# A change to a kernel

A Trainium2 kernel in Tile for eight cores. Each change is traced through the code before it is run; then its result is given, and at the end why.

## The inputs

From the reference program:

~~~python
kernel_name = 'mk_prb_d1_jaxref_r4_9e46e3'
_drawn_inputs = setup_float32
def setup_float32(seed: int=0):
    np.random.seed(seed)
    _w = jnp.asarray
    def _L0_attn_setup():
        import jax, jax.numpy as jnp
        import numpy as np
        B, T, D, H = (2, 512, 256, 16)
        key = jax.random.key(0)
        k0, k1, k2, k3 = jax.random.split(key, 4)
        s = 0.02
        return {'x': jax.random.normal(k0, (B, T, D), dtype=jnp.float32), 'Wqkv': jax.random.normal(k1, (3 * D, D), dtype=jnp.float32) * s, 'Wout': jax.random.normal(k2, (D, D), dtype=jnp.float32) * s, 'bout': jax.random.normal(k3, (D,), dtype=jnp.float32) * s}
    _L0_attn_in = _L0_attn_setup()
    def _L0_ffn_setup():
        import jax, jax.numpy as jnp
        import numpy as np
        BLOCK = 16
        _GRID = jnp.array([0.0, 0.5, 1.0, 1.5, 2.0, 3.0, 4.0, 6.0], dtype=jnp.float32)
        _MID = jnp.array([0.25, 0.75, 1.25, 1.75, 2.5, 3.5, 5.0], dtype=jnp.float32)
        def fp4_quant_dequant(x):
            shape = x.shape
            xb = x.reshape(shape[:-1] + (shape[-1] // BLOCK, BLOCK))
            scale = jnp.max(jnp.abs(xb), axis=-1, keepdims=True) / 6.0
            scale = jnp.maximum(scale, jnp.float32(1e-12))
            xn = xb / scale
            idx = jnp.searchsorted(_MID, jnp.abs(xn))
            q = _GRID[idx] * jnp.sign(xn) * scale
            return q.reshape(shape)
        def fp4_linear(x, w):
            xq = fp4_quant_dequant(x)
            wq = fp4_quant_dequant(w)
            return jnp.einsum('bsk,nk->bsn', xq, wq)
        key = jax.random.key(0)
        k1, k2, k3, k4 = jax.random.split(key, 4)
        H, I = (256, 704)
        x = jax.random.normal(k1, (4, 1024, H), dtype=jnp.float32)
        w_gate = jax.random.normal(k2, (I, H), dtype=jnp.float32) * 0.02
        w_up = jax.random.normal(k3, (I, H), dtype=jnp.float32) * 0.02
        w_down = jax.random.normal(k4, (H, I), dtype=jnp.float32) * 0.02
        return {'x': x, 'w_gate': w_gate, 'w_up': w_up, 'w_down': w_down}
    _L0_ffn_in = _L0_ffn_setup()
    _d = {'L0_attn_x': _L0_attn_in['x'], 'L0_attn_Wqkv': _L0_attn_in['Wqkv'], 'L0_attn_Wout': _L0_attn_in['Wout'], 'L0_attn_bout': _L0_attn_in['bout'], 'L0_ffn_w_gate': _L0_ffn_in['w_gate'], 'L0_ffn_w_up': _L0_ffn_in['w_up'], 'L0_ffn_w_down': _L0_ffn_in['w_down']}
    _x0 = _d['L0_attn_x']
    _d['L0_attn_x'] = jax.random.normal(jax.random.fold_in(jax.random.key(0), 1), (4, 2048, 256), dtype=_x0.dtype)
    del _x0
    return _d
def setup_float32(seed=0):
    import zlib
    import numpy as np
    out = dict(_drawn_inputs(seed))
    spreads = {}
    factors = {'L0_attn_Wqkv': 8.0,
     'L0_attn_Wout': 8.0,
     'L0_attn_bout': 62.08,
     'L0_ffn_w_gate': 8.0,
     'L0_ffn_w_up': 8.0,
     'L0_ffn_w_down': 8.0}
    for name, (base, spread) in spreads.items():
        noise = np.random.default_rng([zlib.crc32(name.encode()), seed]).standard_normal(out[name].shape)
        drawn = base * np.exp(spread * noise) if base else spread * noise
        out[name] = jnp.asarray(drawn.astype(out[name].dtype))
    for name, factor in factors.items():
        out[name] = (out[name] * factor).astype(out[name].dtype)
    return out
def setup_inputs():
    return {k: jnp.asarray(v).astype(jnp.bfloat16) for k, v in setup_float32(0).items()}
~~~

## The kernel

This version passes the check below.

~~~python
import concourse.bass as bass
import concourse.tile as tile
from concourse import mybir
F32 = mybir.dt.float32
BF16 = mybir.dt.bfloat16
F16 = mybir.dt.float16
I32 = mybir.dt.int32
ACT = mybir.ActivationFunctionType
ALU = mybir.AluOpType
AX = mybir.AxisListType
ENG = mybir.EngineType
BIG = -1.0e30
ONES = 65536.0
EPS = 2.0**-84
FLOOR = 2.0**-100
TWO22 = 2.0**22
SIXTH = (1.0 / 6.0) * (1.0 + 2.0**-20)
def input_shard_spec():
    eight = ("core_a", "core_b", "hbm")
    return {
        "L0_attn_x": (("core_a", "core_b"), None, None),
        "L0_ffn_w_gate": (eight, None),
        "L0_ffn_w_up": (eight, None),
        "L0_ffn_w_down": (eight, None),
    }
def _pieces(qlo, qhi, in_order):
    pcs = []
    for m in range(qhi // 64):
        qs = max(qlo, 64 * m)
        pcs.append((m, qs, qhi - qs, 64 * m >= qlo))
    units, rest = [], list(pcs)
    while rest:
        u = [rest.pop(0)]
        left = 512 - u[0][2]
        while True:
            fit = [p for p in rest if p[2] <= left]
            if not fit:
                break
            p = max(fit, key=lambda z: z[2])
            rest.remove(p)
            u.append(p)
            left -= p[2]
        units.append(u)
    if in_order:
        units.sort(key=lambda u: max(p[0] for p in u))
    return units
def kernel(tc, ins, outs):
    nc = tc.nc
    with (
        tc.sbuf_pool(name="const", bufs=1) as const,
        tc.sbuf_pool(name="work", bufs=2) as work,
        tc.sbuf_pool(name="ppool", bufs=6) as ppool,
        tc.tile_pool(name="dram", bufs=2, space=bass.MemoryType.DRAM) as dram,
        tc.tile_pool(name="ps_s", bufs=3, space=bass.MemoryType.PSUM) as ps_s,
        tc.tile_pool(name="ps_o", bufs=1, space=bass.MemoryType.PSUM) as ps_o,
        tc.tile_pool(name="ps_m", bufs=1, space=bass.MemoryType.PSUM) as ps_m,
    ):
        with tc.manual_schedule(engines={ENG.PE, ENG.Activation, ENG.DVE, ENG.Pool}):
            _body(tc, nc, ins, outs, const, work, ppool, dram, ps_s, ps_o, ps_m)
def _body(tc, nc, ins, outs, const, work, ppool, dram, ps_s, ps_o, ps_m):
    x = ins["L0_attn_x"]
    wqkv, wout, bout = ins["L0_attn_Wqkv"], ins["L0_attn_Wout"], ins["L0_attn_bout"]
    wg, wu, wd = ins["L0_ffn_w_gate"], ins["L0_ffn_w_up"], ins["L0_ffn_w_down"]
    out = outs[0]
    rsp = nc.sync.partition_id() % 2
    xv = x[0].rearrange("(t p w) d -> w p t d", p=128, w=2)
    xo = const.tile([128, 8, 256], BF16, name="xo")
    xt = work.tile([128, 8, 256], BF16, name="xt", tag="xt", bufs=1)
    own, oth = xv[bass.ds(rsp, 1)], xv[bass.ds(1 - rsp, 1)]
    wqn = work.tile([128, 6, 256], BF16, name="wqn", tag="h", bufs=4)
    won = const.tile([128, 2, 256], BF16, name="won")
    gun = const.tile([88, 2, 256], BF16, name="gun")
    wdn = work.tile([32, 704], BF16, name="wdn", tag="h", bufs=4)
    woT = [const.tile([128, 256], BF16, name=f"woT{c}") for c in range(4)]
    nc.sync.dma_start(out=xo[:, 4:8], in_=own[0][:, 4:8])
    nc.sync.dma_start(out=xo[:, 0:1], in_=own[0][:, 0:1])
    nc.sync.dma_start(out=xt[:, 0:1], in_=oth[0][:, 0:1])
    nc.scalar.dma_start(out=wqn[:], in_=wqkv.rearrange("(n p) k -> p n k", p=128))
    nc.sync.dma_start(out=xo[:, 1:4], in_=own[0][:, 1:4])
    nc.sync.dma_start(out=xt[:, 1:8], in_=oth[0][:, 1:8])
    nc.sync.dma_start(out=gun[:, 0], in_=wg[:, :])
    nc.sync.dma_start(out=gun[:, 1], in_=wu[:, :])
    nc.sync.dma_start(out=wdn[:], in_=wd[:, :])
    nc.sync.dma_start(out=won[:], in_=wout.rearrange("(n p) k -> p n k", p=128))
    io = const.tile([128, 128], I32, name="io")
    nc.gpsimd.iota(io[:], pattern=[[1, 128]], base=0, channel_multiplier=-1)
    iop = const.tile([128, 1], I32, name="iop")
    nc.gpsimd.iota(iop[:], pattern=[[0, 1]], base=0, channel_multiplier=1)
    iod = const.tile([128, 2, 64], I32, name="iod")
    nc.gpsimd.iota(iod[:], pattern=[[-32, 2], [1, 64]], base=0, channel_multiplier=0)
    zero = const.tile([128, 1], F32, name="zero")
    nc.vector.memset(zero[:], 0.0)
    warm = const.tile([128, 1], F32, name="warm")
    nc.scalar.activation(warm[:], zero[:], ACT.Exp)
    wqT = const.tile([128, 2, 16, 32], BF16, name="wqT")
    wkT = const.tile([128, 2, 16, 32], BF16, name="wkT")
    wvT = const.tile([128, 2, 256], BF16, name="wvT")
    nc.vector.memset(wqT[:], 0.0)
    nc.vector.memset(wkT[:], 0.0)
    neghalf = const.tile([128, 16], F32, name="neghalf")
    nc.vector.memset(neghalf[:], -0.5)
    iof = const.tile([128, 128], F32, name="iof")
    nc.vector.tensor_copy(iof[:], io[:])
    idb = const.tile([128, 128], BF16, name="idb")
    idh = const.tile([128, 128], F16, name="idh")
    nc.vector.tensor_scalar(out=idb[:], in0=iof[:], scalar1=0.0, scalar2=None, op0=ALU.is_equal)
    sel = const.tile([128, 32], BF16, name="sel")
    with nc.allow_low_precision("one-hot sums"):
        nc.vector.tensor_reduce(
            out=sel[:], in_=idb[:].rearrange("p (g j) -> p j g", g=4), axis=AX.X, op=ALU.add
        )
    rowm = const.tile([128, 1], F32, name="rowm")
    nc.vector.tensor_copy(rowm[:], sel[:, 16:17])
    CLS = ((0, 2, 0.0), (2, 8, 20.0), (8, 32, 35.0), (32, 512, 50.0))
    shiftpat = const.tile([128, 512], BF16, name="shiftpat")
    for a, b, c in CLS:
        nc.vector.tensor_scalar(
            out=shiftpat[:, a:b], in0=rowm[:].to_broadcast([128, b - a]), scalar1=-4.0 * c, scalar2=None, op0=ALU.mult
        )
    shift50 = const.tile([128, 1], F32, name="shift50")
    nc.vector.tensor_copy(shift50[:], shiftpat[:, 511:512])
    vA = const.tile([128, 16, 16, 32], BF16, name="vA")
    def masks():
        nc.vector.tensor_scalar(out=iop[:], in0=iop[:], scalar1=31, scalar2=None, op0=ALU.bitwise_and)
        pmod = const.tile([128, 1], F32, name="pmod")
        nc.vector.tensor_copy(pmod[:], iop[:])
        dif = const.tile([128, 2, 64], F32, name="dif")
        nc.vector.tensor_copy(dif[:], iod[:])
        nc.vector.tensor_scalar(out=dif[:], in0=dif[:], scalar1=pmod[:], scalar2=None, op0=ALU.subtract)
        mboth = const.tile([128, 2, 2, 64], BF16, name="mboth")
        for par in range(2):
            nc.vector.tensor_scalar(
                out=mboth[:, par], in0=dif[:], scalar1=float(par), scalar2=BIG, op0=ALU.is_ge, op1=ALU.mult
            )
        nc.vector.tensor_copy(maskk[:, :, 0, :], mboth[:, 1])
        rdv = nc.vector.partition_id() % 2
        nc.vector.tensor_copy(maskk[:, :, 1, :].unsqueeze(1), mboth[:, bass.ds(rdv, 1)])
        nc.vector.tensor_copy(idh[:], idb[:])
    maskk = const.tile([128, 2, 2, 64], BF16, name="maskk")
    mv = const.tile([128, 16, 2], F32, name="mv")
    rstd = const.tile([128, 16], F32, name="rstd")
    ve = const.tile([128, 16], F32, name="ve")
    def src(s):
        return xo[:, s] if s < 8 else xt[:, s - 8]
    nmean = const.tile([128, 16], F32, name="nmean")
    def ln_stats(slots):
        prev = None
        for s in list(slots) + [None]:
            if s is not None:
                st = work.tile([128, 6], F32, name="st", bufs=4)
                nc.vector.bn_stats(out=st[:], in_=src(s))
            if prev:
                nc.vector.bn_aggr(out=mv[:, prev[0]], in_=prev[1][:])
            prev = (s, st)
    def ln_rstd(a, b, step=1):
        sl = slice(a, b, step)
        nc.vector.tensor_scalar(out=ve[:, sl], in0=mv[:, sl, 1], scalar1=1e-5, scalar2=None, op0=ALU.add)
        nc.gpsimd.tensor_tensor(out=rstd[:, sl], in0=ve[:, sl], in1=neghalf[:, sl], op=ALU.pow)
    xnT = work.tile([128, 2, 16, 2, 64], BF16, name="xnT", tag="xnT", bufs=1)
    def ln_apply(s):
        xn = work.tile([128, 256], BF16, name="xn", bufs=4)
        nc.vector.tensor_scalar(
            out=xn[:], in0=src(s), scalar1=mv[:, s, 0:1], scalar2=rstd[:, s : s + 1], op0=ALU.subtract, op1=ALU.mult
        )
        return xn
    def half(dt=F32, shape=None):
        return ps_m.tile(shape or [128, 512], dt, name="m", tag="m")
    def big():
        return ps_s.tile([128, 2, 512], F32, name="s", tag="s")
    def evac(eng, dst, srcap):
        if eng is nc.scalar:
            nc.scalar.activation(dst, srcap, ACT.Identity)
        else:
            nc.vector.tensor_copy(dst, srcap)
    def ln_transpose(banks, slots, xns, eng):
        for i, (s, xn) in enumerate(zip(slots, xns)):
            pt = banks[i // 2].bitcast(BF16).rearrange("p (a k d) -> p a k d", a=4, k=2)[:, i % 2]
            for k in range(2):
                nc.tensor.transpose(pt[:, k], xn[:, k * 128 : (k + 1) * 128], idb[:])
        for i, s in enumerate(slots):
            pt = banks[i // 2].bitcast(BF16).rearrange("p (a k d) -> p a k d", a=4, k=2)[:, i % 2]
            t, par = s % 8, s // 8
            evac(eng, xnT[:, :, 2 * t : 2 * t + 2, par, :], pt.rearrange("p k (m i) -> p k m i", m=2))
    def w_attn(which, eng):
        dst = (wqT, wkT, wvT)[which]
        pt = half(BF16, [128, 2, 256])
        for k in range(2):
            for n in range(2):
                nc.tensor.transpose(
                    pt[:, k, n * 128 : (n + 1) * 128], wqn[:, 2 * which + n, k * 128 : (k + 1) * 128], idb[:]
                )
        if which < 2:
            for k in range(2):
                evac(eng, dst[:, k, :, 0:16], pt[:, k].rearrange("p (h d) -> p h d", h=16))
        else:
            evac(eng, dst[:], pt[:])
    qT = [const.tile([128, 1024], BF16, name=f"qT{c}") for c in range(4)]
    kT = [const.tile([128, 2048], BF16, name=f"kT{c}") for c in range(4)]
    def q_mm(pq, c, g):
        for k in range(2):
            nc.tensor.matmul(
                pq, lhsT=wqT[:, k, 4 * c : 4 * c + 4, :], rhs=xnT[:, k, 8 * g : 8 * g + 8, 0, :],
                start=(k == 0), stop=(k == 1),
            )
    def q_evac(pq, c, g):
        a = 512 * g
        if g:
            nc.vector.tensor_scalar(
                out=qT[c][:, a : a + 512], in0=pq, scalar1=shift50[:], scalar2=None, op0=ALU.add
            )
        else:
            nc.vector.tensor_tensor(out=qT[c][:, 0:512], in0=pq, in1=shiftpat[:], op=ALU.add)
    def k_mm(pk, c, m0, nb):
        for k in range(2):
            nc.tensor.matmul(
                pk, lhsT=wkT[:, k, 4 * c : 4 * c + 4, :], rhs=xnT[:, k, m0 : m0 + nb],
                start=(k == 0), stop=(k == 1),
            )
    def k_evac(pk, c, m0, nb):
        nc.vector.tensor_scalar(
            out=kT[c][:, m0 * 128 : (m0 + nb) * 128], in0=pk, scalar1=rowm[:], scalar2=None, op0=ALU.add
        )
    def k_proj(c, m0, nb):
        pk = half()
        k_mm(pk[:, : nb * 128], c, m0, nb)
        k_evac(pk[:, : nb * 128], c, m0, nb)
    def q_proj(c, g):
        pq = half()
        q_mm(pq[:], c, g)
        q_evac(pq[:], c, g)
    def v_proj(m, n=2, pv=None):
        pv = half()[:] if pv is None else pv
        pv = pv.rearrange("p (m d) -> p m d", m=2)
        for j in range(n):
            for k in range(2):
                nc.tensor.matmul(pv[:, j], lhsT=xnT[:, k, m + j], rhs=wvT[:, k], start=(k == 0), stop=(k == 1))
        nc.vector.tensor_copy(vA[:, m : m + n, :, 0:16], pv[:, :n].rearrange("p m (h d) -> p m h d", h=16))
    oT = [const.tile([128, 1024], BF16, name=f"oT{c}") for c in range(4)]
    def score_offs(unit):
        offs, off = [], 0
        for p in unit:
            offs.append(off)
            off += p[2]
        return offs, off
    def scores(c, unit, offs, ss, heads):
        for (m, q0, w, masked), off in zip(unit, offs):
            for g in heads:
                r = slice(32 * g, 32 * g + 32)
                nc.tensor.matmul(
                    ss[g // 2][:, g % 2, off : off + w], lhsT=kT[c][r, m * 128 : (m + 1) * 128],
                    rhs=qT[c][r, q0 : q0 + w], start=True, stop=not masked, tile_position=(32 * g, 0),
                )
            if masked:
                for hf in range(2):
                    for g in heads:
                        r = slice(32 * g, 32 * g + 32)
                        nc.tensor.matmul(
                            ss[g // 2][:, g % 2, off + 32 * hf : off + 32 * hf + 32], lhsT=maskk[r, hf],
                            rhs=sel[r, :], start=False, stop=(hf == 1), tile_position=(32 * g, 0),
                        )
    def exps(s, tot):
        p = ppool.tile([128, 2, 512], BF16, name="p", tag="p")
        nc.scalar.activation(p[:, :, :tot], s[:, :, :tot], ACT.Exp, scale=0.25)
        return p
    def av(o, c, unit, ps, offs, g0, last):
        for (m, q0, w, masked), off in zip(unit, offs):
            for g in range(4):
                nc.tensor.matmul(
                    o[32 * g : 32 * g + 32, q0 - g0 : q0 - g0 + w], lhsT=vA[:, m, 4 * c + g, :],
                    rhs=ps[g // 2][:, g % 2, off : off + w], start=(m == 0), stop=last and m == unit[-1][0], tile_position=(0, 32 * g),
                )
    two = {}
    def norm_dma(o, c, g0, w, sums):
        n = w // 32
        if w == 512:
            ob = work.tile([128, 512], F32, name="ob", bufs=2)
            rb = work.tile([128, 512], F32, name="rb", bufs=2)
        else:
            if not two:
                two["ob"] = work.tile([128, 4, 256], F32, name="ob2", tag="xt", bufs=1)
                two["rb"] = work.tile([128, 4, 256], F32, name="rb2", tag="xnT", bufs=1)
            ob, rb = two["ob"][:, c], two["rb"][:, c]
        nc.vector.tensor_copy(ob[:, :w], o[:, :w])
        t = ck.dv(0.1 + w * 0.00105)
        lc = work.tile([128, 16], F32, name="lc", bufs=5)
        for g in range(4):
            nc.sync.dma_start(out=lc[32 * g : 32 * g + 32, :n], in_=ob[32 * g + 16 : 32 * g + 17, :w])
        rd = dram.tile([4, 512], F32, name="rd", bufs=5)
        yield t + 4.0, "v"
        rc = work.tile([128, 16], F32, name="rc", bufs=5)
        nc.vector.tensor_scalar(out=rc[:, :n], in0=lc[:, :n], scalar1=FLOOR, scalar2=None, op0=ALU.max)
        nc.vector.reciprocal(rc[:, :n], rc[:, :n])
        t = ck.dv(0.17)
        for g in range(4):
            nc.sync.dma_start(out=rd[g : g + 1, :w], in_=rc[32 * g : 32 * g + 32, :n])
        for g in range(4):
            nc.sync.dma_start(out=rb[32 * g : 32 * g + 32, :w], in_=rd[g : g + 1, :w].to_broadcast([32, w]))
        yield t + 7.0, "v"
        divide(oT[c][:, g0 : g0 + w], ob[:, :w], rb[:, :w], sums)
        ck.dv(0.1 + w * 0.00105)
    acc = const.tile([128, 16], F32, name="acc")
    def divide(dst, num, rec, sums):
        if sums is None:
            nc.vector.tensor_tensor(out=dst, in0=num, in1=rec, op=ALU.mult)
        else:
            nc.vector.scalar_tensor_tensor(
                out=dst, in0=num, scalar=EPS, in1=rec, op0=ALU.add, op1=ALU.mult, accum_out=sums
            )
    def norm_now(o, c, g0, w, sums=None):
        oc = work.tile([128, 128], F32, name="oc", bufs=2)
        nc.vector.tensor_copy(oc[:, :w], o[:, :w])
        rh = work.tile([128, 128], F32, name="rh", bufs=2)
        nc.vector.stream_shuffle(rh[:, :w], oc[:, :w], [16] * 32)
        nc.vector.tensor_scalar(out=rh[:, :w], in0=rh[:, :w], scalar1=FLOOR, scalar2=None, op0=ALU.max)
        nc.vector.reciprocal(rh[:, :w], rh[:, :w])
        divide(oT[c][:, g0 : g0 + w], oc[:, :w], rh[:, :w], sums)
    wsh = const.tile([128, 544], BF16, name="wsh")
    wall = const.tile([128, 8, 544], BF16, name="wall")
    resid = const.tile([128, 8, 256], F32, name="resid")
    xqT = const.tile([128, 2, 1024], F16, name="xqT")
    def quantise(dst, srcap, nblk, np_=128):
        n = nblk * 16
        while flight[0] >= 2:
            yield ck.now + 0.5, "v"
        flight[0] += 1
        am = work.tile([128, 64], F32, name="am", bufs=3)
        sb = srcap.rearrange("p (n e) -> p n e", e=16)
        nc.vector.tensor_reduce(out=am[:np_, :nblk], in_=sb, axis=AX.X, op=ALU.max, apply_absolute_value=True)
        sc = work.tile([128, 2, 64], F32, name="sc", bufs=4)
        nc.vector.tensor_scalar(
            out=sc[:np_, 1, :nblk], in0=am[:np_, :nblk], scalar1=SIXTH, scalar2=1e-12, op0=ALU.mult, op1=ALU.max
        )
        nc.vector.reciprocal(sc[:np_, 0, :nblk], sc[:np_, 1, :nblk])
        bc = [sc[:np_, i, :nblk].unsqueeze(2).to_broadcast([np_, nblk, 16]) for i in range(2)]
        v = work.tile([128, 704], F32, name="qv", bufs=3)
        c = work.tile([128, 704], F32, name="qc", bufs=2)
        vv, cc = v[:np_, :n], c[:np_, :n]
        vb = vv.rearrange("p (n e) -> p n e", e=16)
        td = ck.dv(0.3 + n * 0.00105 + nblk * 0.0061)
        nc.gpsimd.tensor_tensor(out=vb, in0=sb, in1=bc[0], op=ALU.mult)
        yield ck.po(n * 0.0021, td) + 0.1, "v"
        nc.vector.tensor_scalar(
            out=cc.bitcast(I32), in0=vv.bitcast(I32), scalar1=0x7FF00000, scalar2=None, op0=ALU.bitwise_and
        )
        nc.vector.tensor_scalar(out=cc, in0=cc, scalar1=1.5, scalar2=TWO22, op0=ALU.max, op1=ALU.mult)
        td = ck.dv(0.13 + n * 0.00105)
        nc.gpsimd.tensor_tensor(out=vv, in0=vv, in1=cc, op=ALU.add)
        nc.gpsimd.tensor_tensor(out=vv, in0=vv, in1=cc, op=ALU.subtract)
        nc.gpsimd.tensor_tensor(out=dst.rearrange("p (n e) -> p n e", e=16), in0=vb, in1=bc[1], op=ALU.mult)
        flight[0] -= 1
        yield ck.po(n * 0.0063, td) + 0.1, "m"
    def w_chain():
        yield 0, "v"
        nc.vector.memset(wsh[:], 0.0)
        ck.dv(0.2)
        gq = work.tile([88, 2, 256], F16, name="gq", tag="h", bufs=4)
        yield from quantise(gq[:].rearrange("p n k -> p (n k)"), gun[:].rearrange("p n k -> p (n k)"), 32, 88)
        pt = half(F16, [128, 4, 88])
        for k in range(2):
            for j in range(2):
                nc.tensor.transpose(pt[:, 2 * k + j], gq[:, j, k * 128 : (k + 1) * 128], idh[:88, :88])
        nc.vector.tensor_copy(wsh[:, 0:352].bitcast(F16), pt[:].rearrange("p n k -> p (n k)"))
        ck.dv(0.3)
        yield 0, "v"
        dq = const.tile([32, 704], BF16, name="dq")
        yield from quantise(dq[:], wdn[:], 44, 32)
        pt = half(BF16, [128, 6, 32])
        for j in range(6):
            kk = min(128, 704 - 128 * j)
            nc.tensor.transpose(pt[:kk, j], dq[:, 128 * j : 128 * j + kk], idb[:32, :32])
        nc.vector.tensor_copy(wsh[:, 352:512], pt[:, 0:5].rearrange("p j n -> p (j n)"))
        nc.vector.tensor_copy(wsh[0:64, 512:544], pt[0:64, 5])
        t = ck.dv(0.4)
        cc.remote_dma_broadcast_einops(wall[:], wsh[:], remote_sem=cc.sems[0], repeat="R p f -> S p R f")
        cc.wait_inc(cc.sems[0], 16, acquire=[wall[:]])
        yield t + 6.0, "v"
    def w_o_chain():
        yield 0, "v"
        wop = work.tile([128, 2, 16, 32], BF16, name="wop", tag="h", bufs=4)
        nc.gpsimd.memset(wop[:], 0.0)
        nc.gpsimd.tensor_scalar(
            out=wop[:, 0, :, 0:16], in0=won[:, 0].rearrange("p (h d) -> p h d", h=16), scalar1=ONES, scalar2=None,
            op0=ALU.mult,
        )
        nc.gpsimd.tensor_scalar(
            out=wop[:, 1, :, 0:16], in0=won[:, 1].rearrange("p (h d) -> p h d", h=16), scalar1=ONES, scalar2=None,
            op0=ALU.mult,
        )
        yield ck.po(2.0, ck.now), "m"
        for c in (0, 2):
            pt = half(BF16, [128, 2, 2, 128])
            for i in range(2):
                for u in range(2):
                    nc.tensor.transpose(
                        pt[:, i, u], wop[:, u, 4 * (c + i) : 4 * (c + i) + 4, :].rearrange("p h d -> p (h d)"), idb[:]
                    )
            for i in range(2):
                nc.vector.tensor_copy(woT[c + i][:], pt[:, i].rearrange("p u k -> p (u k)"))
            ck.dv(0.4)
            yield 0, "m"
        nc.sync.dma_start(out=woT[0][16:17, :], in_=bout[:].unsqueeze(0))
    def x_chain(t):
        yield 0, "v"
        xq = work.tile([128, 2, 256], F16, name="xq", bufs=2)
        xf = work.tile([128, 2, 256], F32, name="xf", bufs=2)
        for j in range(2):
            nc.vector.tensor_scalar(
                out=xf[:, j], in0=xo[:, t + j], scalar1=mv[:, t + j, 0:1], scalar2=rstd[:, t + j : t + j + 1],
                op0=ALU.subtract, op1=ALU.mult,
            )
        ck.dv(0.5)
        yield from quantise(xq[:].rearrange("p t d -> p (t d)"), xf[:].rearrange("p t d -> p (t d)"), 32)
        pt = half(F16, [128, 2, 2, 128])
        for j in range(2):
            for k in range(2):
                nc.tensor.transpose(pt[:, k, j], xq[:, j, k * 128 : (k + 1) * 128], idh[:])
        nc.vector.tensor_copy(xqT[:, :, t * 128 : (t + 2) * 128], pt[:].rearrange("p k j i -> p k (j i)"))
        ck.dv(0.4)
        xdone.update((t, t + 1))
    gview = [[wall[:, :, 176 * k + 88 * w : 176 * k + 88 * w + 88].bitcast(F16) for w in range(2)] for k in range(2)]
    def ffn_chain(t):
        h = work.tile([128, 704], F32, name="h", tag="h", bufs=4)
        for i in range(2):
            yield 0, "big"
            gu = big()
            def mm(w):
                for k in range(2):
                    nc.tensor.matmul(
                        gu[:, w, :352].rearrange("p (r n) -> p r n", r=4), lhsT=xqT[:, k, t * 128 : (t + 1) * 128],
                        rhs=gview[k][w][:, 4 * i : 4 * i + 4], start=(k == 0), stop=(k == 1),
                    )
                ck.pe(0.6)
            mm(0)
            th = work.tile([128, 352], F32, name="th", bufs=2)
            late.append(lambda gu=gu, th=th: nc.scalar.activation(th[:], gu[:, 0, :352], ACT.Tanh, scale=0.5))
            yield ck.now + 0.8, "v"
            mm(1)
            a = h[:, 352 * i : 352 * i + 352]
            nc.vector.scalar_tensor_tensor(
                out=a, in0=th[:], scalar=1.0, in1=gu[:, 0, :352], op0=ALU.add, op1=ALU.mult
            )
            nc.vector.scalar_tensor_tensor(
                out=a, in0=a, scalar=0.5, in1=gu[:, 1, :352], op0=ALU.mult, op1=ALU.mult
            )
            ck.dv(1.0)
        yield 0, "v"
        hq = work.tile([128, 704], BF16, name="hq", bufs=2)
        yield from quantise(hq[:], h[:], 44)
        hT = work.tile([128, 6, 128], BF16, name="hT", bufs=2)
        pt = half(BF16, [128, 6, 128])
        for j in range(6):
            kk = min(128, 704 - 128 * j)
            nc.tensor.transpose(pt[:kk, j], hq[:, 128 * j : 128 * j + kk], idb[:])
        nc.vector.tensor_copy(hT[:, 0:5], pt[:, 0:5])
        nc.vector.tensor_copy(hT[0:64, 5], pt[0:64, 5])
        td = ck.dv(0.6)
        ck.pe(0.65)
        yield td + 0.1, "m"
        py = half(F32, [128, 256])
        for j in range(6):
            kk = min(128, 704 - 128 * j)
            nc.tensor.matmul(
                py[:], lhsT=hT[:kk, j], rhs=wall[:kk, :, 352 + 32 * j : 384 + 32 * j], start=(j == 0), stop=(j == 5)
            )
        nc.vector.tensor_tensor(out=resid[:, t], in0=py[:], in1=xo[:, t], op=ALU.add)
        ck.dv(0.35)
        ck.pe(1.3)
        fdone.add(t)
    mine = const.tile([128, 8, 256], BF16, name="mine")
    SENDS = ((4, 8), (2, 4), (1, 2), (0, 1))
    every = [const.tile([128, 8, b - a, 256], BF16, name=f"every{i}") for i, (a, b) in enumerate(SENDS[:3])]
    mlast = const.tile([128, 258], BF16, name="mlast")
    elast = const.tile([128, 8, 258], BF16, name="elast")
    bad = const.tile([128, 4], F32, name="bad")
    ov = out.rearrange("b (t p w) d -> w p b t d", p=128, w=2)
    def out_proj(t):
        py = half(F32, [128, 256])
        for c in range(4):
            nc.tensor.matmul(
                py[:], lhsT=oT[c][:, t * 128 : (t + 1) * 128], rhs=woT[c][:], start=(c == 0), stop=(c == 3)
            )
        nc.vector.tensor_tensor(out=mine[:, t] if t else mlast[:, 0:256], in0=py[:], in1=resid[:, t], op=ALU.add)
        ck.dv(0.35)
        ck.pe(0.85)
    def flag(i):
        n = 128 * (SENDS[i][1] - SENDS[i][0])
        ok = work.tile([128, 4], F32, name="ok", bufs=2)
        nc.vector.tensor_scalar(
            out=ok[:], in0=acc[:, 4 * i : 4 * i + 4], scalar1=n * (1.0 + 2.0**-16), scalar2=None, op0=ALU.is_le
        )
        low = work.tile([128, 1], F32, name="low", bufs=2)
        nc.vector.tensor_reduce(out=low[:], in_=ok[:], axis=AX.X, op=ALU.min)
        nc.vector.tensor_scalar(
            out=bad[:, i : i + 1], in0=low[:], scalar1=0.5, scalar2=rowm[:], op0=ALU.is_lt, op1=ALU.mult
        )
    def send(cc, i, sem):
        a, b = SENDS[i]
        if i == 3:
            cc.remote_dma_broadcast_einops(elast[:], mlast[:], remote_sem=sem, repeat="R p f -> S p R f")
        else:
            cc.remote_dma_broadcast_einops(
                every[i][:], mine[:, a:b], remote_sem=sem, repeat="R p t d -> S p R t d"
            )
    def store(cc, i, sem):
        a, b = SENDS[i]
        got = elast if i == 3 else every[i]
        cc.wait_inc(sem, 16, acquire=[got[:]])
        for r in range(2):
            for t in range(b - a):
                g = got[:, :, 0:256] if i == 3 else got[:, :, t]
                (nc.scalar if r and i >= 2 else nc.sync).dma_start(
                    out=ov[r][:, :, a + t], in_=g.rearrange("p (b r) d -> p r b d", r=2)[:, r]
                )
    def slow_path():
        notrow = work.tile([128, 1], F32, name="notrow")
        nc.vector.tensor_scalar(out=notrow[:], in0=rowm[:], scalar1=-1.0, scalar2=1.0, op0=ALU.mult, op1=ALU.add)
        for c in range(4):
            nc.vector.tensor_scalar(out=qT[c][:], in0=qT[c][:], scalar1=notrow[:], scalar2=None, op0=ALU.mult)
        df = iof[:].rearrange("p (b j) -> p b j", b=2)
        fm = work.tile([128, 2, 2, 64], F32, name="fm", tag="qv", bufs=3)
        nc.vector.tensor_scalar(out=fm[:, :, 0], in0=df, scalar1=0.0, scalar2=BIG, op0=ALU.is_gt, op1=ALU.mult)
        fo = work.tile([128, 2, 2, 64], F32, name="fo", tag="qv", bufs=3)
        for r in range(2):
            nc.vector.tensor_scalar(
                out=fo[:, r], in0=df, scalar1=float(r), scalar2=BIG, op0=ALU.is_ge, op1=ALU.mult
            )
        rdv = nc.vector.partition_id() % 2
        nc.vector.tensor_copy(fm[:, :, 1].unsqueeze(1), fo[:, bass.ds(rdv, 1)])
        neg = work.tile([128, 16, 32], BF16, name="neg", tag="qc", bufs=2)
        nc.vector.memset(neg[:], 0.0)
        for t in range(8):
            mx = work.tile([128, 16, 4], F32, name="mx", tag="am", bufs=3)
            nch = (t + 2) // 2
            for c in range(4):
                for pr in range(2):
                    for j in range(nch):
                        w = min(512, 256 * (t + 1) - 512 * j)
                        sp = big()
                        for i in range(2):
                            g = 2 * pr + i
                            r = slice(32 * g, 32 * g + 32)
                            nc.tensor.matmul(
                                sp[:, i, :w], lhsT=qT[c][r, 128 * t : 128 * t + 128],
                                rhs=kT[c][r, 512 * j : 512 * j + w], start=True, stop=True, tile_position=(32 * g, 0),
                            )
                        if j == nch - 1:
                            for i in range(2):
                                nc.vector.tensor_tensor(
                                    out=sp[:, i, w - 256 : w], in0=sp[:, i, w - 256 : w],
                                    in1=fm[:].rearrange("p b r j -> p (b r j)"), op=ALU.add,
                                )
                        h = 4 * c + 2 * pr
                        nc.vector.tensor_reduce(out=mx[:, h : h + 2, j], in_=sp[:, :, :w], axis=AX.X, op=ALU.max)
            m1 = work.tile([128, 16], F32, name="m1")
            nc.vector.tensor_reduce(out=m1[:], in_=mx[:, :, :nch], axis=AX.X, op=ALU.max)
            nc.vector.tensor_scalar(out=neg[:, :, 16], in0=m1[:], scalar1=-1.0, scalar2=None, op0=ALU.mult)
            for c in range(4):
                pt = half(BF16, [128, 128])
                nc.tensor.transpose(pt[:], neg[:, 4 * c : 4 * c + 4, :].rearrange("p g j -> p (g j)"), idb[:])
                q = qT[c][:, 128 * t : 128 * t + 128]
                nc.vector.tensor_tensor(out=q, in0=q, in1=pt[:], op=ALU.add)
        for ta, tb in SENDS:
            for c in range(4):
                o = ps_o.tile([128, 512], F32, name="o", tag="o")
                units = _pieces(128 * ta, 128 * tb, False)
                for ui, unit in enumerate(units):
                    offs, tot = score_offs(unit)
                    ss = [big(), big()]
                    scores(c, unit, offs, ss, (0, 1, 2, 3))
                    ps = [exps(p, tot) for p in ss]
                    av(o, c, unit, ps, offs, 128 * ta, ui == len(units) - 1)
                for a in range(ta, tb):
                    norm_now(o[:, 128 * (a - ta) : 128 * (a - ta) + 128], c, 128 * a, 128)
        for t in range(8):
            out_proj(t)
        with tc.collective(
            replica_groups=[list(range(8))], shared_outs=[elast[:]] + [e[:] for e in every], sems=len(SENDS)
        ) as c2:
            for i in range(len(SENDS)):
                send(c2, i, c2.sems[i])
                store(c2, i, c2.sems[i])
    class Clock:
        now = dve = pool = 0.0
        credit = 1.0
        used = 0.0
        def pe(self, cost):
            self.credit -= cost
            self.used += cost
        def dv(self, cost):
            self.dve = max(self.dve, self.now) + cost
            return self.dve
        def po(self, cost, after):
            self.pool = max(self.pool, after + 0.15) + cost
            return self.pool
    ck = Clock()
    TRACE = False
    xdone, fdone, late, flight = set(), set(), [], [0]
    class Bg:
        def __init__(self):
            self.procs, self.mused = [], 0
        def add(self, name, gen, front=False):
            e = [name, gen, 0, "v"]
            self.procs.insert(0 if front else len(self.procs), e)
            self.step(e)
        def step(self, e):
            try:
                e[2], e[3] = next(e[1])
            except StopIteration:
                self.procs.remove(e)
        def run(self, ms, slack, bigs=0):
            did = False
            ms = ms - self.mused if ms else 0
            while ck.dve <= ck.now + slack:
                for e in self.procs:
                    if e[2] <= ck.now + 0.3 and (ck.credit > 0 or e[3] == "v") and (e[3] == "v" or e[3] == "m" and ms or e[3] == "big" and bigs):
                        break
                else:
                    break
                if e[3] == "m":
                    ms -= 1
                    self.mused += 1
                if e[3] == "big":
                    bigs -= 1
                    did = True
                self.step(e)
            return did
        def need(self, *names):
            for e in list(self.procs):
                while e in self.procs and e[0] in names:
                    self.step(e)
    bg = Bg()
    cc_cm = tc.collective(
        replica_groups=[list(range(8))], shared_outs=[wall[:], elast[:]] + [e[:] for e in every], sems=1 + len(SENDS)
    )
    cc = cc_cm.__enter__()
    def warm_pe(n):
        wb = half()
        for _ in range(n):
            nc.tensor.matmul(
                wb[:], lhsT=wqT[:, 0, 0:4, :], rhs=wkT[:, 0].rearrange("p a b -> p (a b)"), start=True, stop=True
            )
    warm_pe(6)
    for which in (0, 1):
        w_attn(which, nc.scalar)
    warm_pe(6)
    ln_stats((4, 5, 6, 7))
    ln_rstd(4, 8)
    ln_stats((0, 8))
    ln_rstd(0, 9, 8)
    ln_stats((1, 9))
    hb = [big(), big()]
    for i, s in enumerate((4, 5, 6, 7)):
        ln_transpose([hb[i // 2][:, i % 2]], (s,), [ln_apply(s)], nc.scalar)
    hb = half()
    ln_transpose([hb[:]], (0, 8), [ln_apply(0), ln_apply(8)], nc.vector)
    nc.gpsimd.memset(vA[:, 0:2, :, 16:32], ONES)
    ln_stats((2, 10))
    ln_rstd(1, 3)
    ln_rstd(9, 11)
    nc.gpsimd.memset(vA[:, 2:16, :, 16:32], ONES)
    hb = big()
    k_mm(hb[:, 1, :256], 0, 0, 2)
    q_mm(hb[:, 0], 0, 1)
    k_evac(hb[:, 1, :256], 0, 0, 2)
    q_evac(hb[:, 0], 0, 1)
    kv_head = []
    PAIRS = {1: (1, 9, 2, 10), 3: (3, 11, 12), 5: (13, 14), 7: (15,)}
    xns = {}
    def kv_stats(t):
        ln_stats(PAIRS[t])
        if t == 3:
            ln_rstd(3, 4)
            ln_rstd(11, 13)
        else:
            ln_rstd(PAIRS[t][0], PAIRS[t][-1] + 1)
        ck.dv(0.45 * len(PAIRS[t]))
    def kv_apply(t):
        xns[t] = [ln_apply(s) for s in PAIRS[t]]
        ck.dv(0.27 * len(PAIRS[t]))
    def kv_t(t):
        hb = big()
        ln_transpose([hb[:, 0], hb[:, 1]], PAIRS[t], xns[t], nc.vector)
        ck.dv(0.2 * len(PAIRS[t]))
        ck.pe(0.2 * len(PAIRS[t]))
    def kv_k(t):
        n = min(2, 8 - t)
        k_proj(0, 2 * t, 2 * n)
        ck.dv(0.35 * n)
        ck.pe(0.45 * n)
    def kv_v(t):
        n = min(2, 8 - t)
        pb = big()
        for i in range(2 * n):
            for k in range(2):
                nc.tensor.matmul(
                    pb[:, i // 2, 256 * (i % 2) : 256 * (i % 2) + 256], lhsT=xnT[:, k, 2 * t + i], rhs=wvT[:, k],
                    start=(k == 0), stop=(k == 1),
                )
        nc.vector.tensor_copy(
            vA[:, 2 * t : 2 * t + 2 * n, :, 0:16], pb[:, :n].rearrange("p b (m h d) -> p (b m) h d", m=2, h=16)
        )
        ck.dv(0.6 * n)
        ck.pe(0.9 * n)
    def v_first():
        w_attn(2, nc.vector)
        v_proj(0)
        ck.dv(1.2)
    kv_apply(1)
    BEFORE = {
        0: [(kv_t, 1)], 1: [(kv_k, 1)], 2: [(kv_v, 1)], 3: [(kv_t, 3)], 4: [(kv_k, 3)], 5: [(kv_v, 3)],
        6: [(kv_t, 5)], 7: [(kv_k, 5)], 8: [(kv_v, 5)], 9: [(kv_t, 7)], 10: [(kv_k, 7)], 11: [(kv_v, 7)],
    }
    AFTER = {0: [(kv_stats, 3)], 2: [(kv_apply, 3)], 4: [(kv_stats, 5)], 5: [(kv_apply, 5)], 7: [(kv_stats, 7)], 8: [(kv_apply, 7)]}
    def kq(c):
        for m0 in range(0, 16, 4):
            yield 0, "m"
            k_proj(c, m0, 4)
            ck.dv(0.7)
            ck.pe(0.9)
        for g in (1, 0):
            yield 0, "m"
            q_proj(c, g)
            ck.dv(0.7)
            ck.pe(0.9)
    def q00():
        yield 0, "m"
        q_proj(0, 0)
        ck.dv(0.7)
        ck.pe(0.9)
    def x_all(tiles):
        for t in tiles:
            yield from x_chain(t)
    def ffn_all(tiles):
        for t in tiles:
            while t not in xdone or any(e[0] == "w" for e in bg.procs):
                yield ck.now + 1, "v"
            yield from ffn_chain(t)
    bg.add("w", w_chain())
    bg.add("x", x_all((4, 6, 0, 2)))
    for i, t in enumerate((4, 5, 6, 7)):
        bg.add(f"f{i}", ffn_all((t, t - 4)))
    bg.add("wo", w_o_chain())
    bg.add("q0", q00())
    for c in (1, 2, 3):
        bg.add(f"kq{c}", kq(c))
    work_list = []
    for gi, (ta, tb) in enumerate(SENDS):
        for c in range(4):
            units = _pieces(128 * ta, 128 * tb, gi == 0 and c == 0)
            for ui, unit in enumerate(units):
                work_list.append((gi, c, ui, unit, ui == len(units) - 1))
    def finish(i):
        yield 0, "v"
        a, b = SENDS[i]
        while any(e[0] == f"n{i}" for e in bg.procs) or not all(t in fdone for t in range(a, b)):
            yield ck.now + 0.5, "v"
        for t in range(a, b):
            yield 0, "m"
            out_proj(t)
        flag(i)
        send(cc, i, cc.sems[1 + i])
        yield ck.now + WAITS[i], "v"
        if i < 2:
            store(cc, i, cc.sems[1 + i])
    WAITS = (20.0, 12.0, 0.0)
    def after_av(gi, c, o, last):
        if not last:
            return
        a, b = SENDS[gi]
        sums = acc[:, 4 * gi + c : 4 * gi + c + 1]
        if gi < 2:
            bg.add(f"n{gi}", norm_dma(o, c, 128 * a, 128 * (b - a), sums), True)
        else:
            norm_now(o, c, 128 * a, 128 * (b - a), sums)
            ck.dv(1.3)
        if c == 3 and gi < 3:
            bg.add("fin", finish(gi), True)
    prev = None
    o = None
    borrowed = False
    for gi, c, ui, unit, last in work_list:
        if ui == 0:
            if gi == 0 and c:
                bg.need(f"kq{c}")
            if gi == 1 and c == 0:
                bg.need("q0")
        if gi == 0 and c == 0 and ui:
            pass
        offs, tot = score_offs(unit)
        bg.mused = 0
        ss = [big(), big()]
        for _ in range(int((1000 - ck.used / 0.00083) / 450) if gi < 2 else 0):
            nc.tensor.matmul(ss[0][:, 0], lhsT=idb[:], rhs=qT[0][:, 512:1024], start=True, stop=True)
        ck.used = 0.0
        if borrowed:
            scores(c, unit, offs, ss, (0, 1))
            if prev:
                av(*prev[0])
                after_av(*prev[1])
                prev = None
            scores(c, unit, offs, ss, (2, 3))
        else:
            scores(c, unit, offs, ss, (0, 1, 2, 3))
        first = gi == 0 and c == 0
        if first and ui in BEFORE:
            borrowed = False
            for f, t in BEFORE[ui]:
                f(t)
                borrowed = f is not kv_k
            if ui == 0:
                v_first()
        else:
            borrowed = bg.run(0, 2.5, 1)
        pa = exps(ss[0], tot)
        for f in late:
            f()
            ck.now += 0.35
        late.clear()
        pb = exps(ss[1], tot)
        ck.now += tot * 4 * 0.000833 + 0.1
        ck.credit = min(2.0, ck.credit + 1.8)
        if TRACE:
            print(f"{ck.now:7.1f} dve {ck.dve - ck.now:5.1f} pool {ck.pool - ck.now:5.1f} credit {ck.credit:5.1f}", gi, c, ui, [(e[0], round(e[2] - ck.now, 1), e[3]) for e in bg.procs], sorted(fdone))
        if first:
            for f, t in AFTER.get(ui, ()):
                f(t)
            if ui == 5:
                masks()
                ck.dv(1.0)
            if ui >= 6:
                bg.run(0, 0.5)
            if 6 <= ui <= 11:
                bg.step(next(e for e in bg.procs if e[0] == "kq1"))
                bg.mused = 1
        else:
            e = next((e for e in bg.procs if e[0] == f"kq{c + 1}"), None)
            if gi == 0 and ui in (1, 3, 5, 7, 9, 10) and e:
                bg.step(e)
                bg.mused = 1
            bg.run(1, 2.0)
        if prev:
            av(*prev[0])
            after_av(*prev[1])
        if ui == 0:
            o = ps_o.tile([128, 512], F32, name="o", tag="o")
        prev = ((o, c, unit, (pa, pb), offs, 128 * SENDS[gi][0], last), (gi, c, o, last))
        if not first or ui >= 5:
            bg.run(1, 1.0 if first else 2.0)
    av(*prev[0])
    after_av(*prev[1])
    for _ in range(500):
        if not bg.procs:
            break
        ck.now += 1.0
        ck.credit = 100.0
        for f in late:
            f()
        late.clear()
        bg.run(9, 100, 9)
    flag(3)
    nc.vector.memset(mlast[:, 257:258], 0.0)
    nc.vector.tensor_reduce(out=mlast[:, 256:257], in_=bad[:], axis=AX.X, op=ALU.max)
    out_proj(0)
    send(cc, 3, cc.sems[4])
    store(cc, 2, cc.sems[3])
    store(cc, 3, cc.sems[4])
    cc_cm.__exit__(None, None, None)
    anyf = const.tile([128, 1], BF16, name="anyf")
    nc.vector.tensor_reduce(out=anyf[:], in_=elast[:, :, 256], axis=AX.X, op=ALU.max)
    pf = half(F32, [1, 1])
    nc.tensor.matmul(pf[:], lhsT=anyf[:], rhs=anyf[:], start=True, stop=True)
    flagi = const.tile([1, 1], I32, name="flagi")
    nc.vector.tensor_copy(flagi[:], pf[:])
    redo = nc.values_load(flagi[0:1, 0:1], min_val=0, max_val=128)
    with tc.If(redo > 0):
        slow_path()
~~~

## The check

Each version is built for the chip and then run in the instruction-level simulator with its race detector on. The run must end, and the outputs must be finite and agree with the reference within bounds. A version can fail by a data race, a semaphore race, a deadlock, NaN or inf, wrong values, a read of memory that it has not written, or a refusal by the build. The simulator fills memory that was never written with NaN and refuses most reads of bytes that still belong to an earlier tile. Tile gives a tile its slot at its first write; tiles of one tag take their slots in the order in which the code first writes them, while other ready work may be reordered; a deadlock over slots is found when the kernel is built. The race detector takes semaphore waits and drains, with what follows from them, as order. Queue order serves between TensorE's matmuls and transposes, except in the row-tile case below; on another engine it does not order a compute instruction's write after an earlier compute instruction's read, whatever the distance. It also counts as data races, when nothing orders them, two engines on one PSUM bank and 32-partition quadrant, reads included; two matmuls from different row tiles of one tiling mode into one bank and quadrant; and two Pool instructions in which different Q7 cores both read or both write the same 16 partitions, the cores being counted from each operand's start partition. A wait on an engine's compute instruction covers its earlier compute instructions. Most reads of SBUF or PSUM bytes last written under another tensor's name are refused, padding included.

## Change 1, to the kernel above

~~~diff
--- before.py
+++ after.py
@@ -11,7 +11,8 @@
 ENG = mybir.EngineType
 BIG = -1.0e30
 ONES = 65536.0
-EPS = 2.0**-84
+LOWEST = 2.0**-70
+HIGHEST = 3.0e38
 FLOOR = 2.0**-100
 TWO22 = 2.0**22
 SIXTH = (1.0 / 6.0) * (1.0 + 2.0**-20)
@@ -269,51 +270,24 @@
                     o[32 * g : 32 * g + 32, q0 - g0 : q0 - g0 + w], lhsT=vA[:, m, 4 * c + g, :],
                     rhs=ps[g // 2][:, g % 2, off : off + w], start=(m == 0), stop=last and m == unit[-1][0], tile_position=(0, 32 * g),
                 )
-    two = {}
-    def norm_dma(o, c, g0, w, sums):
+    rsum = const.tile([128, 4, 4, 16], F32, name="rsum")
+    def norm(o, c, g0, w, sm=None):
         n = w // 32
-        if w == 512:
-            ob = work.tile([128, 512], F32, name="ob", bufs=2)
-            rb = work.tile([128, 512], F32, name="rb", bufs=2)
-        else:
-            if not two:
-                two["ob"] = work.tile([128, 4, 256], F32, name="ob2", tag="xt", bufs=1)
-                two["rb"] = work.tile([128, 4, 256], F32, name="rb2", tag="xnT", bufs=1)
-            ob, rb = two["ob"][:, c], two["rb"][:, c]
-        nc.vector.tensor_copy(ob[:, :w], o[:, :w])
-        t = ck.dv(0.1 + w * 0.00105)
-        lc = work.tile([128, 16], F32, name="lc", bufs=5)
-        for g in range(4):
-            nc.sync.dma_start(out=lc[32 * g : 32 * g + 32, :n], in_=ob[32 * g + 16 : 32 * g + 17, :w])
-        rd = dram.tile([4, 512], F32, name="rd", bufs=5)
-        yield t + 4.0, "v"
-        rc = work.tile([128, 16], F32, name="rc", bufs=5)
-        nc.vector.tensor_scalar(out=rc[:, :n], in0=lc[:, :n], scalar1=FLOOR, scalar2=None, op0=ALU.max)
-        nc.vector.reciprocal(rc[:, :n], rc[:, :n])
-        t = ck.dv(0.17)
-        for g in range(4):
-            nc.sync.dma_start(out=rd[g : g + 1, :w], in_=rc[32 * g : 32 * g + 32, :n])
-        for g in range(4):
-            nc.sync.dma_start(out=rb[32 * g : 32 * g + 32, :w], in_=rd[g : g + 1, :w].to_broadcast([32, w]))
-        yield t + 7.0, "v"
-        divide(oT[c][:, g0 : g0 + w], ob[:, :w], rb[:, :w], sums)
-        ck.dv(0.1 + w * 0.00105)
-    acc = const.tile([128, 16], F32, name="acc")
-    def divide(dst, num, rec, sums):
-        if sums is None:
-            nc.vector.tensor_tensor(out=dst, in0=num, in1=rec, op=ALU.mult)
-        else:
-            nc.vector.scalar_tensor_tensor(
-                out=dst, in0=num, scalar=EPS, in1=rec, op0=ALU.add, op1=ALU.mult, accum_out=sums
-            )
-    def norm_now(o, c, g0, w, sums=None):
-        oc = work.tile([128, 128], F32, name="oc", bufs=2)
-        nc.vector.tensor_copy(oc[:, :w], o[:, :w])
-        rh = work.tile([128, 128], F32, name="rh", bufs=2)
-        nc.vector.stream_shuffle(rh[:, :w], oc[:, :w], [16] * 32)
-        nc.vector.tensor_scalar(out=rh[:, :w], in0=rh[:, :w], scalar1=FLOOR, scalar2=None, op0=ALU.max)
-        nc.vector.reciprocal(rh[:, :w], rh[:, :w])
-        divide(oT[c][:, g0 : g0 + w], oc[:, :w], rh[:, :w], sums)
+        ot = work.tile([128, 512], F32, name="ot", bufs=2)
+        nc.vector.transpose(ot[:, :w], o[:, :w])
+        ob = ot[:, :w].rearrange("p (n d) -> p n d", d=32)
+        if sm is None:
+            sm = work.tile([128, 16], F32, name="sm")[:]
+        nc.vector.tensor_scalar(out=sm[:, :n], in0=ob[:, :, 16], scalar1=FLOOR, scalar2=None, op0=ALU.max)
+        rc = work.tile([128, 16], F32, name="rc", bufs=2)
+        nc.vector.reciprocal(rc[:, :n], sm[:, :n])
+        on = work.tile([128, 512], BF16, name="on", bufs=2)
+        nc.vector.tensor_tensor(
+            out=on[:, :w].rearrange("p (n d) -> p n d", d=32), in0=ob,
+            in1=rc[:, :n].unsqueeze(2).to_broadcast([128, n, 32]), op=ALU.mult,
+        )
+        nc.vector.transpose(oT[c][:, g0 : g0 + w], on[:, :w])
+        ck.dv(0.5 + 0.0033 * w)
     wsh = const.tile([128, 544], BF16, name="wsh")
     wall = const.tile([128, 8, 544], BF16, name="wall")
     resid = const.tile([128, 8, 256], F32, name="resid")
@@ -483,15 +457,14 @@
         ck.dv(0.35)
         ck.pe(0.85)
     def flag(i):
-        n = 128 * (SENDS[i][1] - SENDS[i][0])
-        ok = work.tile([128, 4], F32, name="ok", bufs=2)
-        nc.vector.tensor_scalar(
-            out=ok[:], in0=acc[:, 4 * i : 4 * i + 4], scalar1=n * (1.0 + 2.0**-16), scalar2=None, op0=ALU.is_le
-        )
+        n = 4 * (SENDS[i][1] - SENDS[i][0])
+        ends = work.tile([128, 2], F32, name="ends", bufs=2)
+        nc.vector.tensor_reduce(out=ends[:, 0:1], in_=rsum[:, i, :, :n], axis=AX.XY, op=ALU.min)
+        nc.vector.tensor_reduce(out=ends[:, 1:2], in_=rsum[:, i, :, :n], axis=AX.XY, op=ALU.max)
         low = work.tile([128, 1], F32, name="low", bufs=2)
-        nc.vector.tensor_reduce(out=low[:], in_=ok[:], axis=AX.X, op=ALU.min)
-        nc.vector.tensor_scalar(
-            out=bad[:, i : i + 1], in0=low[:], scalar1=0.5, scalar2=rowm[:], op0=ALU.is_lt, op1=ALU.mult
+        nc.vector.tensor_scalar(out=low[:], in0=ends[:, 0:1], scalar1=LOWEST, scalar2=None, op0=ALU.is_lt)
+        nc.vector.scalar_tensor_tensor(
+            out=bad[:, i : i + 1], in0=ends[:, 1:2], scalar=HIGHEST, in1=low[:], op0=ALU.is_gt, op1=ALU.max
         )
     def send(cc, i, sem):
         a, b = SENDS[i]
@@ -569,8 +542,7 @@
                     scores(c, unit, offs, ss, (0, 1, 2, 3))
                     ps = [exps(p, tot) for p in ss]
                     av(o, c, unit, ps, offs, 128 * ta, ui == len(units) - 1)
-                for a in range(ta, tb):
-                    norm_now(o[:, 128 * (a - ta) : 128 * (a - ta) + 128], c, 128 * a, 128)
+                norm(o, c, 128 * ta, 128 * (tb - ta))
         for t in range(8):
             out_proj(t)
         with tc.collective(
@@ -752,7 +724,7 @@
     def finish(i):
         yield 0, "v"
         a, b = SENDS[i]
-        while any(e[0] == f"n{i}" for e in bg.procs) or not all(t in fdone for t in range(a, b)):
+        while not all(t in fdone for t in range(a, b)):
             yield ck.now + 0.5, "v"
         for t in range(a, b):
             yield 0, "m"
@@ -767,12 +739,7 @@
         if not last:
             return
         a, b = SENDS[gi]
-        sums = acc[:, 4 * gi + c : 4 * gi + c + 1]
-        if gi < 2:
-            bg.add(f"n{gi}", norm_dma(o, c, 128 * a, 128 * (b - a), sums), True)
-        else:
-            norm_now(o, c, 128 * a, 128 * (b - a), sums)
-            ck.dv(1.3)
+        norm(o, c, 128 * a, 128 * (b - a), rsum[:, gi, c])
         if c == 3 and gi < 3:
             bg.add("fin", finish(gi), True)
     prev = None
@@ -788,11 +755,19 @@
             pass
         offs, tot = score_offs(unit)
         bg.mused = 0
-        ss = [big(), big()]
-        for _ in range(int((1000 - ck.used / 0.00083) / 450) if gi < 2 else 0):
+        small = False
+        if small:
+            s4 = big()[:].rearrange("p b (i q) -> p (b i) q", q=256)
+            ss = [s4[:, 0:2], s4[:, 2:4]]
+        else:
+            ss = [big(), big()]
+        for _ in range(int((1000 - ck.used / 0.00083) / 450) if gi < 2 and not small else 0):
             nc.tensor.matmul(ss[0][:, 0], lhsT=idb[:], rhs=qT[0][:, 512:1024], start=True, stop=True)
         ck.used = 0.0
-        if borrowed:
+        if small:
+            scores(c, unit, offs, ss, (0, 2))
+            scores(c, unit, offs, ss, (1, 3))
+        elif borrowed:
             scores(c, unit, offs, ss, (0, 1))
             if prev:
                 av(*prev[0])
@@ -811,12 +786,18 @@
                 v_first()
         else:
             borrowed = bg.run(0, 2.5, 1)
-        pa = exps(ss[0], tot)
+        if small:
+            p4 = ppool.tile([128, 4, 256], BF16, name="p", tag="p")
+            nc.scalar.activation(p4[:, :, :tot], s4[:, :, :tot], ACT.Exp, scale=0.25)
+            pa, pb = p4[:, 0:2], p4[:, 2:4]
+        else:
+            pa = exps(ss[0], tot)
         for f in late:
             f()
             ck.now += 0.35
         late.clear()
-        pb = exps(ss[1], tot)
+        if not small:
+            pb = exps(ss[1], tot)
         ck.now += tot * 4 * 0.000833 + 0.1
         ck.credit = min(2.0, ck.credit + 1.8)
         if TRACE:
~~~

### Trace

1. The hunks in order.
 - Constants: `EPS` goes; `LOWEST` = 2^-70 and `HIGHEST` = 3.0e38 come.
 - `norm_dma`, `norm_now`, `divide`, `two` and `acc` go. `rsum` (const, [128,4,4,16] F32) and `norm` come, with work tags `ot`, `sm`, `rc`, `on`. It reads `o` in PSUM and writes `oT[c]`.
 - `flag` now reads `rsum` through `ends` and `low` and writes `bad[:, i]`.
 - `slow_path` calls `norm` once per group and head group.
 - `finish` drops its wait for the `n{i}` generators.
 - `after_av` calls `norm` directly for every group.
 - `small = False` adds dead branches around scores and exps.

2. Block layout. `nc.vector.transpose(ot[:, :w], o[:, :w])`: the Trainium skill (VectorE, three transpose paths) says a VectorE transpose gives independently transposed 32×32 blocks, not one full transpose. So `o[32g+d, 32n+j]` lands at `ot[32g+j, 32n+d]`. With w = 512, 256, 128, 128, the count n = 16, 8, 4, 4 is whole. The view "p (n d) -> p n d" with d=32 puts head feature d last and query 32n+j on partition 32g+j. Column d=16 is o row 32g+16, which holds the ones column sum because `vA[..., 16:32]` is ONES. The second transpose sends `on[32g+j, 32n+d]` back to `oT[32g+d, 32n+j]`. That is the layout `out_proj` contracts with `woT[c]`.

3. Are values kept? `rc` = 1/max(sum, FLOOR), broadcast over d on the right partition and block. `on` is BF16, and the last transpose moves BF16 to BF16, so one rounding remains, as in the old product. Row 16 becomes sum/sum = 1, which multiplies `bout` in `woT[0][16:17]`. Rows 17 to 31 become 1 and meet zeros of `wop`. Loss of EPS = 2^-84 matters only for tiny sums. Values hold.

4. Operand legality. The first transpose has F32 in PSUM and F32 out in SBUF; the second is BF16 on both sides. VectorE may read PSUM, and the instruction has one tensor input. The transpose page gives no dtype list, so a rule on F32 there is not stated; data widths match on both sides. The `tensor_tensor` has `ob` and a broadcast `rc`, both SBUF and both starting at partition 0, so the quadrant hang condition is absent. `ob[:, :, 16]` is a step of 32 elements along the row, which stays in the partition.

5. Is all of `o` written before it is read? For gi=0 the first piece m=0 has q0=512, w=512 and start, over all four 32-partition quadrants, so columns 0 to 511 are written. For gi=1, w=256, columns 0 to 255 only, and `o[:, :w]` stops there. For gi=3, w=128. Nothing unwritten is read.

6. Slot of `o`, bufs=1. At the first unit of c=1 the order is `av(*prev[0])`, `after_av(*prev[1])`, then `o = ps_o.tile(...)`. The transpose is the only reader of the old `o`, and it is traced before the new tile's first matmul. In the borrowed branch `av` and `after_av` come even earlier. So PE's next write to the bank waits for the VectorE read, with no bank conflict. The transpose itself waits for the last `av`, which waits for its own exps: no cycle.

7. Slots of `ot`, `rc`, `on`: two buffers each, and all writers and readers are VectorE instructions inside one call. A third call reuses the first call's slots after its readers, which precede it in program order; Tile emits the waits. `sm` is either `rsum[:, gi, c]` or a two-buffer work tile in the slow path. Closed.

8. `rsum` coverage. Call (gi, c) writes `rsum[:, gi, c]` columns 0 to n-1. `flag(i)` uses n = 4*(b-a): 16, 8, 4, 4, equal to w/32. Groups 0 to 2 flag from `finish`, added only at c == 3 after that call's `norm`; `flag(3)` runs after the last `after_av`. All four c are written, and the unwritten tail is not touched.

9. `flag` semantics. The reduction over axes X and Y of [128,4,n] gives [128,1]. `low` = 1 if the minimum is under 2^-70, then `bad` = max(max > 3e38, low). Every partition is now a genuine (head, query) pair, so dropping the `rowm` mask is right. The old test fired when EPS/sum passed about 2^-16 on average, near 2^-68, so the threshold is comparable.
 Could ordinary data set it? Projections have deviation about 0.16*16 = 2.6, and scores after 0.25 about 6.6. With shift 50 and a best score near 5, exp(-45)*65536 is about 2^-49, above 2^-70. Row 0 with score -25 and no shift gives about 2^-20. Even a set flag only runs the slow path. An infinite sum gives max > 3e38, so it is caught.

10. Slow path. `norm(o, c, 128 * ta, 128 * (tb - ta))` uses w = 512, 256, 128, 128, all filled by `av` with the same g0. `sm` is a fresh tile, and its columns 0 to n-1 are written before `reciprocal`. The row maximum is subtracted there, so sums are about 65536 or more. Closed.

11. Removed waits. `finish` waited for `n{i}` because the division was a delayed step; now the write to `oT` precedes `bg.add("fin", ...)` in the trace, and `out_proj` depends on it through tile history. The `xt` and `xnT` tags lose `ob2` and `rb2`, which removes slot waits. No semaphore of `cc` changes: sends still use `cc.sems[1 + i]`, with stores 0 and 1 in `finish` and 2 and 3 at the end.

12. Background order. `ck.dv(0.5 + 0.0033 * w)` charges 2.19 for w=512, against roughly 0.64 + 0.17 + 0.64 = 1.45 before, so steps may shift by a unit. Can the `h` tag (4 slots) then deadlock? Four f generators hold at most four `h` tiles; they start only after "w" is gone, which frees `gq` and `wdn`. `wop` is the fifth candidate. Its Pool memset is a ready "v" step during the first head group, while w waits on Pool and its broadcast; no `norm` runs before c=1, so that part is untouched. Its two "m" steps stand before the kq generators in the list, and each f needs two "big" steps at one per unit, so four live `h` tiles come many units later. The exact simulated schedule cannot be formed in full; no cycle appears.
 Quantise still holds `flight` to 2 under `qv` bufs=3 and `qc` bufs=2.

13. Dead branches. With `small = False`, `ss`, `pa` and `pb` are made as before, and the warm matmul count is the same expression. SBUF shrinks: `ob` and `rb` (8192 B), `oc` and `rh` (2048 B) leave; `ot` (4096), `on` (2048) and `rsum` (1024) come. The `dram` pool is left without tiles; nothing printed forbids that.

14. Weighing. No fault was reached. The riskiest new access is the F32 transpose straight out of the single `o` bank; it closes by `after_av` standing before `o = ps_o.tile(...)`, and by the block layout being undone by the second transpose. Residual doubt is the F32 transpose's builder rules and the shifted background order. The forecast is a pass.

Verdict before the run: it passes the check (chance of passing: 81 in 100).

### Result

The version passed the check.

## Why change 1 passed

A near version failed with a data race:

~~~text
concourse.bass_interp.WorkerRaceCondition: Worker process crashed during simulation: 1 (exit code 1), 2 (exit code 1), 3 (exit code 1), 4 (exit code 1), 5 (exit code 1), 6 (exit code 1), 7 (exit code 1), 8 (exit code 1)
[cut]
~~~

From that version to this one:

~~~diff
--- before.py
+++ after.py
@@ -756,5 +756,5 @@
         offs, tot = score_offs(unit)
         bg.mused = 0
-        small = tot <= 256
+        small = False
         if small:
             s4 = big()[:].rearrange("p b (i q) -> p (b i) q", q=256)
~~~

The pass rests on `small = False`. Each head's scores then go to `ss = [big(), big()]`, where `ss[g // 2][:, g % 2]` is a separate 2 KiB bank, so within a unit the row tiles set by `tile_position=(32 * g, 0)` never meet in one bank.

With `small = tot <= 256`, `s4` cuts one `big()` into four 256-column parts. Heads 0 and 1 then share one bank, and heads 2 and 3 the other. `scores(c, unit, offs, ss, (0, 2))` followed by `(1, 3)` changes only issue order. Nothing waits between head 0 and head 1, and both write all 128 partitions of that bank.

The rule comes from the check's text and from the Trainium skill (PSUM): two TensorE writes from different row tiles of one tiling mode into one bank and quadrant need explicit synchronisation.

The branch was live in the near version. The units of group 0 include one of 256 columns, group 1 one of 128, and group 3 one of 192. The first is `gi` 0, `c` 0, `ui` 9. The printed message is only `WorkerRaceCondition` and names no pair, so head 0 against head 1, or 2 against 3, is the likely pair. The one-line diff switches this placement. It also switches the single exponential over `s4`, the skipped `borrowed` branch and the skipped filler matmuls, but of these only the placement matches a race that the check lists.

The trace in hindsight. The forecast was right. Step 13 decided it for the risk that mattered: `small = False` keeps `ss`, `pa` and `pb` as before. It stopped there and did not see that the dead branch puts two row tiles in one bank. Step 14 put the greatest risk elsewhere.

No step that the forecast rests on was found false. Step 12 has one slip of count: `w_o_chain` yields "m" three times, not two. The first two lead to the transposes that read `wop`, and the last only to the `bout` DMA, so the argument about the `h` slots is unchanged.

Recounted: `ck.dv` charge 2.19 against 1.45, `rsum` 1024 B, and n of 16, 8, 4, 4 all hold.

Step 12 rested on an order it could not form in full ("no cycle appears"), and step 4 on an unstated dtype rule. The pass settles both for the build and simulator, not for the chip.

To carry over. When row-tiled matmuls are packed into fewer PSUM tiles, check that each row tile keeps its own bank; reordering the issue does not order writes across row tiles. A branch held off by a constant should still be read for what the constant prevents.
